# A change to a kernel

A Trainium2 kernel in raw Bass. Each change is traced through the code before it is run; then its result is given, and at the end why.

## The inputs

From the reference program:

~~~python
kernel_name = 'mk_seq_preln_d1_jaxref_r4_2f3dc3'
~~~

The reference program's inputs, by name, type and shape:

~~~text
L0_attn_x: float32 [32, 512, 256]
L0_attn_w1: float32 [256, 256]
L0_attn_w2: float32 [256, 256]
L0_attn_w3: float32 [256, 256]
L0_attn_conv_w: float32 [256, 1, 3]
L0_attn_conv_b: float32 [256]
L0_attn_A_w: float32 [512, 256]
L0_attn_A_b: float32 [512]
L0_attn_B_w: float32 [512, 256]
L0_attn_B_b: float32 [512]
L0_attn_C_w: float32 [256, 512]
L0_attn_C_b: float32 [256]
L0_attn_D_w: float32 [256, 256]
L0_attn_D_b: float32 [256]
L0_attn_dl_w: float32 [512, 256]
L0_attn_dl_b: float32 [512]
L0_ffn_weight: float32 [256, 256]
L0_ffn_ln_gamma: float32 [256]
L0_ffn_ln_beta: float32 [256]
~~~

## The kernel

This version passes the check below. Parts that the changes do not touch are left out, as marked.

~~~python
from contextlib import ExitStack
import numpy as np
import concourse.bass as bass
from concourse import mybir
P = 128
F32 = mybir.dt.float32
F32R = mybir.dt.float32r
ALU = mybir.AluOpType
ACT = mybir.ActivationFunctionType
AX = mybir.AxisListType
LN_EPS = 1e-5
FFN_LN_EPS = 1e-3
# ... lines 13 to 28 left out
def build(nc, x, w1T, w2T, w3T, dlT, AT, BT, CT, DT, ffn_w, columns, gamma_row, beta_row, out):
    B, L, D = x.shape
    H = dlT.shape[1]
    CD = D // P
    HD = H // P
    TT = L // P
    XW = D + 2
# ... lines 36 to 40 left out
    with ExitStack() as ctx:
        def sb(name, shape, dt=F32):
            return ctx.enter_context(nc.sbuf_tensor(name, shape, dt))
        def sem(name):
            return ctx.enter_context(nc.semaphore(name))
        NAMES = [("w1", CD, D), ("dl", CD, H), ("A", CD, H), ("B", CD, H), ("C", HD, D), ("D", CD, D), ("w2", CD, D),
                 ("w3", CD, D)]
        w_hi = {n: sb(f"{n}_hi", [P, k, o], F32R) for n, k, o in NAMES}
        w_lo = {n: sb(f"{n}_lo", [P, k, o], F32R) for n, k, o in NAMES}
        wq = sb("wq", [P, CD, D], F32R)
        ident = sb("ident", [P, P])
        ident_r = sb("ident_r", [P, P], F32R)
        ones = sb("ones", [P, P])
        neg_half = sb("neg_half", [P, TT])
        cols = sb("cols", [P, n_cols])
        cd_b = sb("cd_b", [P, CD])
        g_row = sb("g_row", [P, D])
        b_row = sb("b_row", [P, D])
        hi_run = sb("hi_run", [P, TT, D])
        lo_run = sb("lo_run", [P, TT, D])
        scal = sb("scal", [P, 16])
        x_in = sb("x_in", [P, 2, TT, D])
# ... lines 63 to 69 stand in the diff
        xs = sb("xs", [P, CD, L])
        xs_hi = sb("xs_hi", [P, 2, CD, L], F32R)
        xs_lo = sb("xs_lo", [P, 2, CD, L], F32R)
        temps = sb("temps", [P, 10 * L])
        def temp(k):
            return temps[:, k * 2 * L:(k + 1) * 2 * L].rearrange("p (r l) -> p r l", r=2)
        softp, delta, cumul, gated, hsum = temp(0), temp(1), temp(2), temp(3), temp(4)
        h_hi = sb("h_hi", [P, 2, HD, L], F32R)
        h_lo = sb("h_lo", [P, 2, HD, L], F32R)
        s_buf = sb("s_buf", [P, CD, L])
        s_hi = sb("s_hi", [P, CD, L], F32R)
        s_lo = sb("s_lo", [P, CD, L], F32R)
        gate = sb("gate", [P, CD, L])
        z_buf = sb("z_buf", [P, CD, L])
        z_hi = sb("z_hi", [P, CD, L], F32R)
        z_lo = sb("z_lo", [P, CD, L], F32R)
        x1 = sb("x1", [P, 2, TT, XW])
        x1_stat = sb("x1_stat", [P, TT, 6])
        x1_mv = sb("x1_mv", [P, TT, 2])
        x1_tmp = sb("x1_tmp", [P, 2, TT])
        x1n = sb("x1n", [P, TT, D])
        stage_at, raw = 0, {}
        for name, k, o in NAMES:
            if name == "C":
                raw[name] = x1n[:, :, :].rearrange("p t d -> p (t d)").rearrange("p (k o) -> p k o", k=k)
# ... lines 95 to 98 left out
        raw_ffn = s_buf
        R1 = 4
        x1_in = temps[:, 0:R1 * TT * XW].rearrange("p (r t d) -> p r t d", r=R1, t=TT)
        xn2 = x_in
        xc = [z_buf, gate]
        q_hi, q_lo = xs_hi, xs_lo
        y_out = [xn, x1n]
        hb = ctx.enter_context(nc.psum_tensor("hidden_banks", [P, 6, L], F32))
        mb = ctx.enter_context(nc.psum_tensor("misc_banks", [P, 2, L], F32))
        d_x = [sem(f"d_x{r}") for r in range(2)]
        d_store = [sem(f"d_store{r}") for r in range(2)]
        d_x1 = [sem(f"d_x1_{r}") for r in range(4)]
        d_out = [sem(f"d_out{r}") for r in range(2)]
        d_res = sem("d_res")
# ... lines 113 to 135 stand in the diff
            return cols[:, col_at[name] + m:col_at[name] + m + 1]
        def wait(eng, s, value):
            if isinstance(value, int) and value <= 0:
                return
            eng.wait_ge(s, value)
        def nth(n, r, slots):
            return 16 // slots * (n - r) + 16
        def hold(eng):
            eng.sem_inc(held, 1)
        def run_steps(eng, step):
            for t in range(4):
                step(t, t % 2, t < B, 0 <= t - 1 < B, t >= 2, t >= 3)
            with eng.Fori(2, B // 2 - 1) as i:
                for u in range(2):
                    step(2 * i + u, u, True, True, True, True)
            for t in range(B - 2, B + 2):
                step(t, t % 2, t < B, t - 1 < B, True, True)
        block = ctx.enter_context(nc.Block())
# ... lines 154 to 160 stand in the diff
            for name, _, _ in NAMES:
                sp.dma_start(raw[name], w_dram[name].rearrange("(k p) o -> p k o", p=P)).then_inc(d_w[name], 16)
                if name == "w1":
                    sp.dma_start(cols[:, :], columns).then_inc(d_cols, 16)
                    sp.dma_start(x_in[:, 1, :, :], x_v[1]).then_inc(d_x[1], 16)
            sp.dma_start(raw_ffn[:, :, 0:D], ffn_w.rearrange("(k p) o -> p k o", p=P)).then_inc(d_wf, 16)
            sp.dma_start(g_row[:, :], gamma_row.partition_broadcast(P)).then_inc(d_rows, 16)
            sp.dma_start(b_row[:, :], beta_row.partition_broadcast(P)).then_inc(d_rows, 16)
            def step(t, u, front, hidden, back, back_before):
                if front and not (isinstance(t, int) and t + 2 >= B):
                    load_x(t + 2, u)
                if back:
                    n = t - 2
                    wait(sp, v_x1, 2 * n)
                    sp.dma_start(x_res[:, :, :], x_v[bass.ds(n, 1)].rearrange("o p t d -> (o p) t d")).then_inc(d_res, 16)
                    sp.wait_ge(g_x1stat, n + 1)
                    sp.dma_start(scratch[bass.ds(n, 1)].rearrange("o p f -> (o p) f"),
                                 x1[:, u, :, :].rearrange("p t d -> p (t d)")).then_inc(d_store[u], 16)
# ... lines 179 to 187 left out
            def load_x1(n, r):
                wait(sp, q_fin, 2 * (n - R1) + 2)
                sp.dma_start(x1_in[:, r, :, :].rearrange("p t d -> p (t d)"),
                             scratch[bass.ds(n, 1)].rearrange("o p f -> (o p) f")).then_inc(d_x1[r], 16)
            def store(n, r):
                sp.wait_ge(q_fin, 2 * n + 2)
                sp.dma_start(out_v[bass.ds(n, 1)].rearrange("o p t d -> (o p) t d"), y_out[r][:, :, :]).then_inc(d_out[r], 16)
            sp.wait_ge(g_hlo, HD * B)
            sp.wait_ge(a_hhi, HD * B)
            for r in range(2):
                sp.wait_ge(d_store[r], nth(B - 2 + r, r, 2))
# ... lines 199 to 203 left out
            with sp.Fori(2, B // 4) as i:
# ... lines 205 to 207 left out
            for n in range(B - R1, B):
                store(n, n % 2)
            for r in range(2):
                sp.wait_ge(d_out[r], nth(B - 2 + r, r, 2))
        @block.tensor
        def _(pe):
            def product(bank, name, m, x_hi, x_lo, first=True, last=True):
                kt = w_hi[name].shape[1]
                for k in range(kt):
                    hi = w_hi[name][:, k, m * P:(m + 1) * P]
                    lo = w_lo[name][:, k, m * P:(m + 1) * P]
                    pe.matmul(bank, hi, x_hi[:, k, :], start=(first and k == 0), stop=False)
# ... lines 220 to 260 stand in the diff
                    pe.wait_ge(a_hhi, HD * n + HD)
                    pe.wait_ge(g_hlo, HD * n + HD)
                    if front:
# ... lines 264 to 281 stand in the diff
                    pe.wait_ge(v_xnlo, CD * t + CD)
                    for m in range(CD):
                        if back:
# ... lines 285 to 310 stand in the diff
            pe.wait_ge(v_init, 3)
            run_steps(pe, step)
            pe.wait_ge(v_chain, 1)
            pe.transpose(hb[0:1, 0, 0:P], scal[:, 1:2], ident[:, :]).then_inc(p_small, 1)
            pe.wait_ge(v_chain, 2)
            pe.matmul(hb[:, 1, 0:1], ones[0:1, :], scal[0:1, 2:3], start=True, stop=True).then_inc(p_small, 1)
            def y_bank(r, half):
                return hb[:, 4 + half, :] if r == 0 else mb[:, half, :]
            def transposes(n, r):
                pe.wait_ge(q_norm, n + 1)
                wait(pe, q_evac, CD * (n - 1))
                for c in range(CD):
                    for i in range(TT):
                        done = pe.transpose(hb[:, 2 * r + c, i * P:(i + 1) * P], xn2[:, r, i, c * P:(c + 1) * P], ident[:, :])
                    done.then_inc(q_T, 1)
            def projection(n, r):
                pe.wait_ge(q_lo0, n + 1)
                pe.wait_ge(q_lo1, n + 1)
                wait(pe, q_fin, 2 * (n - 1))
                for i in range(TT):
                    acc = y_bank(r, i // 2)[:, (i % 2) * D:(i % 2 + 1) * D]
                    tok = slice(i * P, (i + 1) * P)
                    for k in range(CD):
                        pe.matmul(acc, q_hi[:, r, k, tok], wq[:, k, :], start=(k == 0), stop=False)
                        done = pe.matmul(acc, q_lo[:, r, k, tok], wq[:, k, :], start=False, stop=(k == CD - 1))
                    if i % 2 == 1:
                        done.then_inc(q_y, 1)
# ... lines 338 to 341 left out
                projection(n, n)
            with pe.Fori(1, B // 2 - 1) as i:
                for u in range(2):
                    transposes(2 * i + u + 1, 1 - u)
                    projection(2 * i + u, u)
            transposes(B - 1, 1)
            projection(B - 2, 0)
            projection(B - 1, 1)
# ... lines 350 to 363 stand in the diff
                act.activation(cumul[:, j % 2, :], cumul[:, j % 2, :], ACT.Exp, scale=-1.0).then_inc(a_decay, 1)
            def hidden_hi(n, r, j):
                act.wait_ge(v_h, HD * n + j + 1)
# ... lines 367 to 419 stand in the diff
                        act.wait_ge(p_w1, CD * t + c + 1)
                        wait(act, v_xslo, CD * t)
                        if first and t == 0:
                            act.wait_ge(d_cols, 16)
                        act.activation(xs[:, c, :], mb[:, c, :], ACT.Identity, scale=col("conv_w1", c),
# ... lines 425 to 452 stand in the diff
                    act.wait_ge(q_T, CD * n + c + 1)
                    wait(act, q_lo1, n - 1)
                    wait(act, q_lo0, n - 1)
                    act.activation(xc[r][:, c, :], hb[:, 2 * r + c, :], ACT.Identity, scale=scal[:, 6 + c:7 + c],
                                   bias=scal[:, 8 + c:9 + c]).then_inc(q_evac, 1)
            def split_hi(n, r):
                wait(act, q_y, 2 * (n - 1))
                for c in range(CD):
# ... lines 461 to 466 left out
            with act.Fori(1, B // 2 - 1) as i:
                for u in range(2):
                    split_hi(2 * i + u, u)
                    evacuate(2 * i + u + 1, 1 - u)
            split_hi(B - 2, 0)
            evacuate(B - 1, 1)
            split_hi(B - 1, 1)
        @block.vector
        def _(dve):
            def raw_f32(ap):
# ... lines 477 to 483 stand in the diff
                dve.wait_ge(v_xstat, 2 * n + 1)
                hold(dve)
# ... lines 486 to 504 stand in the diff
            dve.tensor_copy(ident_r[:, :], ident[:, :]).then_inc(v_init, 1)
            dve.wait_ge(d_wf, 16)
            dve.tensor_reduce(scal[:, 0:1], raw_ffn[:, :, 0:D], AX.XY, ALU.add, apply_absolute_value=True).then_inc(v_init, 1)
            dve.wait_ge(p_small, 1)
            dve.tensor_scalar(scal[:, 3:4], hb[:, 5, 0:1], 1.0 / (D * D), None, ALU.mult).then_inc(v_chain_w, 1)
            dve.wait_ge(v_chain_w, 1)
            dve.tensor_scalar(scal[:, 4:5], scal[:, 3:4], Q_EPS, None, ALU.add).then_inc(v_chain_w, 1)
            dve.wait_ge(v_chain_w, 2)
# ... lines 513 to 515 left out
            dve.tensor_scalar(wf, wf, scal[:, 5:6], ROUND_MAGIC, ALU.mult, ALU.add).then_inc(v_chain_w, 1)
            dve.wait_ge(v_chain_w, 4)
            dve.tensor_scalar(wf, wf, ROUND_MAGIC, 1.0, ALU.subtract, ALU.min).then_inc(v_chain_w, 1)
            dve.wait_ge(v_chain_w, 5)
            dve.tensor_scalar(wq[:, :, :], wf, -1.0, None, ALU.max).then_inc(v_init, 1)
            for k, (name, _, _) in enumerate(NAMES[4:]):
                split_weight(k + 4, name)
            dve.wait_ge(d_cols, 16)
            dve.tensor_tensor(cd_b[:, :], cols[:, col_at["C_b"]:col_at["C_b"] + CD],
                              cols[:, col_at["D_b"]:col_at["D_b"] + CD], ALU.add).then_inc(v_init, 1)
            dve.memset(hi_run[:, :, :], -BIG)
            dve.memset(lo_run[:, :, :], BIG).then_inc(v_init, 1)
            def cap(n, j):
# ... lines 529 to 557 stand in the diff
                    dve.wait_ge(v_init, 5)
                else:
                    dve.wait_ge(v_ext, n)
                dve.tensor_tensor(hi_run[:, :, :], hi_run[:, :, :], x1n[:, :, :], ALU.max)
# ... lines 562 to 600 stand in the diff
                        dve.scalar_tensor_tensor(out=xs[:, c, 1:L], in0=mb[:, c, 0:L - 1], scalar=col("conv_w0", c),
                                                 in1=xs[:, c, 1:L], op0=ALU.mult, op1=ALU.add).then_inc(v_tap, 1)
# ... lines 603 to 619 stand in the diff
                    for half in range(2):
                        dve.wait_ge(p_mix, 2 * n + half + 1)
                        dve.tensor_tensor(x1[:, u, 2 * half:2 * half + 2, 0:D], x_res[:, 2 * half:2 * half + 2, :],
                                          mb[:, half, :].rearrange("p (t d) -> p t d", t=2), ALU.add).then_inc(v_x1, 1)
                    wait(dve, g_x1stat, n)
                    for i in range(TT):
                        if i % 2 == 0:
                            dve.wait_ge(v_x1, 2 * n + i // 2 + 1)
                        done = dve.bn_stats(x1_stat[:, i, :], x1[:, u, i, 0:D])
                    done.then_inc(v_x1st, 1)
                    dve.wait_ge(v_x1st, 2 * n + 1)
                    hold(dve)
                    for i in range(TT):
                        done = dve.bn_aggr(x1_mv[:, i, :], x1_stat[:, i, :])
                    done.then_inc(v_x1st, 1)
            run_steps(dve, step)
            extrema(B - 1)
# ... lines 637 to 641 left out
            dve.wait_ge(v_ext, B)
# ... lines 643 to 662 left out
            def normalise(n, r, r4):
                dve.wait_ge(d_x1[r4], nth(n, r4, 4))
                wait(dve, q_T, CD * (n - 1))
                for i in range(TT):
                    done = dve.tensor_scalar(xn2[:, r, i, :], x1_in[:, r4, i, 0:D], x1_in[:, r4, i, D:D + 1],
# ... lines 668 to 676 left out
            def finish(n, r, r4):
                wait(dve, d_out[r], nth(n - 2, r, 2))
                for half in range(2):
                    dve.wait_ge(q_y, 2 * n + half + 1)
                    src = hb[:, 4 + half, :] if r == 0 else mb[:, half, :]
                    dve.scalar_tensor_tensor(out=y_out[r][:, 2 * half:2 * half + 2, :], in0=src.rearrange("p (t d) -> p t d", t=2),
                                             scalar=scal[:, 13:14], in1=x1_in[:, r4, 2 * half:2 * half + 2, 0:D],
                                             op0=ALU.mult, op1=ALU.add).then_inc(q_fin, 1)
# ... lines 685 to 695 left out
            with dve.Fori(1, B // 4 - 1) as i:
                for u4 in range(4):
                    step2(4 * i + u4, u4 % 2, u4, True, True)
            for t in range(B - 4, B):
                step2(t, t % 2, t % 4, True, t + 1 < B)
            finish(B - 1, 1, 3)
        @block.gpsimd
        def _(pool):
            chain = [0]
            def chained(ins):
                chain[0] += 1
                ins.then_inc(g_chain_0, 1)
                pool.wait_ge(g_chain_0, chain[0])
            chained(pool.memset(ident[:, :], 0.0))
            chained(pool.memset(ones[:, :], 1.0))
# ... lines 711 to 723 stand in the diff
                pool.tensor_scalar(x1_tmp[:, 0, :], x1_mv[:, :, 1], 1.0 + FFN_LN_EPS, LN_EPS * FFN_LN_EPS,
                                   ALU.mult, ALU.add).then_inc(g_x1a, 1)
                pool.tensor_scalar(x1_tmp[:, 1, :], x1_mv[:, :, 0], -1.0, 0.0, ALU.mult, ALU.add).then_inc(g_x1a, 1)
                pool.wait_ge(g_x1a, 2 * n + 2)
                wait(pool, d_store[r], nth(n - 2, r, 2))
                wait(pool, a_x1n, n - 1)
                pool.tensor_tensor(x1[:, r, :, D], x1_tmp[:, 0, :], neg_half[:, :], ALU.pow).then_inc(g_x1b, 1)
                pool.wait_ge(g_x1b, n + 1)
                pool.tensor_tensor(x1[:, r, :, D + 1], x1_tmp[:, 1, :], x1[:, r, :, D], ALU.mult).then_inc(g_x1stat, 1)
            def hidden_lo(n, r, j):
                pool.wait_ge(a_hhi, HD * n + j + 1)
                if j == 0:
# ... lines 736 to 742 stand in the diff
                if back:
                    hidden_lo(n, u, HD - 1)
                if hidden:
# ... lines 746 to 752 stand in the diff
                        pool.wait_ge(a_zhi, CD * n + m + 1)
                        pool.tensor_tensor(z_lo[:, m, :], z_buf[:, m, :], z_hi[:, m, :].bitcast(F32),
                                           ALU.subtract).then_inc(g_zlo, 1)
                if hidden:
                    hidden_lo(t - 1, 1 - u, 2)
                if back:
                    x1_rstd_of(n, u)
            run_steps(pool, step)
            def split_lo(n, r):
                pool.wait_ge(q_hi_s, CD * n + 1)
                pool.tensor_tensor(q_lo[:, r, 0, :], xc[r][:, 0, :], q_hi[:, r, 0, :].bitcast(F32),
                                   ALU.subtract).then_inc(q_lo0, 1)
            with pool.Fori(0, B // 2) as i:
                for u in range(2):
                    split_lo(2 * i + u, u)
def kernel(**inputs):
# ... lines 769 to 771 left out
    D, H = a["attn_w1"].shape[0], a["attn_A_w"].shape[0]
# ... lines 773 to 778 left out
    where, _ = column_layout(D, H)
# ... lines 780 to 791 left out
~~~

## The check

Each version is built for the chip and then run in the instruction-level simulator with its race detector on. The run must end, and the outputs must be finite and agree with the reference within bounds. A version can fail by a data race, a semaphore race, a deadlock, NaN or inf, wrong values, a read of memory that it has not written, or a refusal by the build. The simulator fills memory that was never written with NaN and refuses most reads of bytes that still belong to an earlier tile.

## Change 1, to the kernel above

~~~diff
--- before.py
+++ after.py
@@ -63,7 +63,8 @@
         x_res = sb("x_res", [P, TT, D])
         x_stat = sb("x_stat", [P, TT, 6])
         x_mv = sb("x_mv", [P, TT, 2])
-        x_rstd = sb("x_rstd", [P, TT])
+        x_tmp = sb("x_tmp", [P, 2, TT])
+        x_norm = sb("x_norm", [P, 2, TT])
         xn = sb("xn", [P, TT, D])
         xn_hi = sb("xn_hi", [P, CD, L], F32R)
         xn_lo = sb("xn_lo", [P, CD, L], F32R)
@@ -113,23 +114,23 @@
         d_w = {n: sem(f"d_w_{n}") for n, _, _ in NAMES}
         d_wf, d_cols, d_rows = sem("d_wf"), sem("d_cols"), sem("d_rows")
         g_const = sem("g_const")
-        g_xrstd, g_hlo, g_zlo, g_x1stat, g_chain = (sem(n) for n in ("g_xrstd", "g_hlo", "g_zlo", "g_x1stat", "g_chain"))
+        g_xrstd, g_hlo, g_zlo, g_x1stat = (sem(n) for n in ("g_xrstd", "g_hlo", "g_zlo", "g_x1stat"))
         a_whi = sem("a_whi")
-        a_xnhi, a_tap, a_xs, a_xshi = (sem(n) for n in ("a_xnhi", "a_tap", "a_xs", "a_xshi"))
+        a_xn, a_xnhi, a_tap, a_xs, a_xshi = (sem(n) for n in ("a_xn", "a_xnhi", "a_tap", "a_xs", "a_xshi"))
         a_exp, a_ln, a_decay, a_hhi = (sem(n) for n in ("a_exp", "a_ln", "a_decay", "a_hhi"))
         a_s, a_shi, a_gate, a_zhi, a_x1n = (sem(n) for n in ("a_s", "a_shi", "a_gate", "a_zhi", "a_x1n"))
-        p_xT, p_w1, p_prod, p_ssm, p_gate, p_mix, p_small = (
-            sem(n) for n in ("p_xT", "p_w1", "p_prod", "p_ssm", "p_gate", "p_mix", "p_small"))
+        p_xT, p_w1, p_dl, p_A, p_B, p_ssm, p_gate, p_mix, p_small = (
+            sem(n) for n in ("p_xT", "p_w1", "p_dl", "p_A", "p_B", "p_ssm", "p_gate", "p_mix", "p_small"))
         v_init, v_wlo = sem("v_init"), sem("v_wlo")
-        v_xstat, v_xn, v_xnlo, v_tap, v_conv, v_xslo = (
-            sem(n) for n in ("v_xstat", "v_xn", "v_xnlo", "v_tap", "v_conv", "v_xslo"))
+        v_xstat, v_xnlo, v_tap, v_conv, v_xslo = (
+            sem(n) for n in ("v_xstat", "v_xnlo", "v_tap", "v_conv", "v_xslo"))
         v_cap, v_delta, v_da, v_cum, v_gated, v_h = (
             sem(n) for n in ("v_cap", "v_delta", "v_da", "v_cum", "v_gated", "v_h"))
         v_slo, v_z, v_x1, v_x1st, v_ext, v_chain = (
             sem(n) for n in ("v_slo", "v_z", "v_x1", "v_x1st", "v_ext", "v_chain"))
         held = sem("held")
         v_chain_w, v_chain_g = sem("v_chain_w"), sem("v_chain_g")
-        g_chain_0, g_x1a, g_x1b = sem("g_chain_0"), sem("g_x1a"), sem("g_x1b")
+        g_chain_0, g_xa, g_xb, g_x1a, g_x1b = (sem(n) for n in ("g_chain_0", "g_xa", "g_xb", "g_x1a", "g_x1b"))
         q_norm, q_T, q_evac, q_clip, q_hi_s, q_lo0, q_lo1, q_y, q_fin = (
             sem(n) for n in ("q_norm", "q_T", "q_evac", "q_clip", "q_hi", "q_lo0", "q_lo1", "q_y", "q_fin"))
         def col(name, m):
@@ -154,7 +155,7 @@
         @block.sync
         def _(sp):
             def load_x(n, r):
-                wait(sp, v_xn, n - 1)
+                wait(sp, a_xn, n - 1)
                 sp.dma_start(x_in[:, r, :, :], x_v[bass.ds(n, 1)].rearrange("o p t d -> (o p) t d")).then_inc(d_x[r], 16)
             sp.dma_start(x_in[:, 0, :, :], x_v[0]).then_inc(d_x[0], 16)
             w_dram = {"w1": w1T, "dl": dlT, "A": AT, "B": BT, "C": CT, "D": DT, "w2": w2T, "w3": w3T}
@@ -220,41 +221,28 @@
                     pe.matmul(bank, hi, x_lo[:, k, :], start=False, stop=False)
                     done = pe.matmul(bank, lo, x_hi[:, k, :], start=False, stop=(last and k == kt - 1))
                 return done
-            def hidden_products(n, u, j, which):
+            def hidden_product(n, u, j, k):
                 q = HD * n + j
-                xh, xl = xs_hi[:, 1 - u], xs_lo[:, 1 - u]
-                for k in which:
-                    if k == 0:
-                        if j == 0:
-                            pe.wait_ge(v_xslo, CD * n + CD)
-                        wait(pe, v_delta, q - 1)
-                    elif k == 1:
-                        wait(pe, v_da, q - 1)
-                    else:
-                        wait(pe, v_gated, q - 1)
-                    product(hb[:, 3 * (j % 2) + k, :], ("dl", "A", "B")[k], j, xh, xl).then_inc(p_prod, 1)
-            def step(t, u, front, hidden, back, back_before):
-                first = isinstance(t, int)
-                if hidden:
-                    if first and t == 1:
-                        pe.wait_ge(v_wlo, 4)
-                    hidden_products(t - 1, u, 0, (0, 1, 2))
-                if front:
-                    pe.wait_ge(v_xn, t + 1)
-                    if first and t == 0:
-                        pe.wait_ge(g_const, 1)
-                    if back_before:
-                        pe.wait_ge(v_x1, 2 * (t - 2))
-                    else:
-                        wait(pe, v_conv, CD * t)
-                    for c in range(CD):
-                        for i in range(TT):
-                            done = pe.transpose(mb[:, c, i * P:(i + 1) * P], xn[:, i, c * P:(c + 1) * P], ident[:, :])
-                        done.then_inc(p_xT, 1)
-                if hidden:
-                    hidden_products(t - 1, u, 1, (0, 1, 2))
-                if back:
-                    n = t - 2
+                if (j, k) == (0, 0):
+                    pe.wait_ge(v_xslo, CD * n + CD)
+                wait(pe, (v_delta, v_da, v_gated)[k], q - 1)
+                product(hb[:, 3 * (j % 2) + k, :], ("dl", "A", "B")[k], j, xs_hi[:, 1 - u], xs_lo[:, 1 - u]).then_inc(
+                    (p_dl, p_A, p_B)[k], 1)
+            def transpose_x(t, first, back_before):
+                pe.wait_ge(a_xn, t + 1)
+                if first and t == 0:
+                    pe.wait_ge(g_const, 1)
+                if back_before:
+                    pe.wait_ge(v_x1, 2 * (t - 2))
+                else:
+                    wait(pe, v_conv, CD * t)
+                for c in range(CD):
+                    for i in range(TT):
+                        done = pe.transpose(mb[:, c, i * P:(i + 1) * P], xn[:, i, c * P:(c + 1) * P], ident[:, :])
+                    done.then_inc(p_xT, 1)
+            def ssm_product(t, u, m, first, front):
+                n = t - 2
+                if m == 0:
                     if first and t == 2:
                         pe.wait_ge(v_wlo, len(NAMES))
                         pe.wait_ge(v_init, 1)
@@ -264,18 +252,58 @@
                         pe.wait_ge(v_xnlo, CD * t + CD)
                     else:
                         pe.wait_ge(v_x1, 2 * n)
-                    for m in range(CD):
-                        product(mb[:, m, :], "D", m, xs_hi[:, u], xs_lo[:, u], last=False)
-                        product(mb[:, m, :], "C", m, h_hi[:, u], h_lo[:, u], first=False).then_inc(p_ssm, 1)
-                if hidden:
-                    hidden_products(t - 1, u, 2, (0, 1))
-                if back:
-                    pe.wait_ge(v_slo, CD * n + CD)
+                product(mb[:, m, :], "D", m, xs_hi[:, u], xs_lo[:, u], last=False)
+                product(mb[:, m, :], "C", m, h_hi[:, u], h_lo[:, u], first=False).then_inc(p_ssm, 1)
+            def mix(t, front):
+                n = t - 2
+                pe.wait_ge(a_zhi, CD * n + CD)
+                pe.wait_ge(g_zlo, CD * n + CD)
+                for i in range(TT):
+                    if front and i % 2 == 0:
+                        pe.wait_ge(v_conv, CD * t + i // 2 + 1)
+                    acc = mb[:, i // 2, (i % 2) * D:(i % 2 + 1) * D]
+                    tok = slice(i * P, (i + 1) * P)
+                    for k in range(CD):
+                        pe.matmul(acc, z_hi[:, k, tok], w_hi["w3"][:, k, :], start=(k == 0), stop=False)
+                        pe.matmul(acc, z_hi[:, k, tok], w_lo["w3"][:, k, :], start=False, stop=False)
+                        pe.matmul(acc, z_lo[:, k, tok], w_hi["w3"][:, k, :], start=False, stop=(k == CD - 1))
+                    for k in range(CD):
+                        part = mb[:, i // 2, (i % 2) * D + k * P:(i % 2) * D + (k + 1) * P]
+                        pe.matmul(part, s_hi[:, k, tok], ident_r[:, :], start=False, stop=True, skip_group_check=True)
+                        done = pe.matmul(part, s_lo[:, k, tok], ident_r[:, :], start=False, stop=True,
+                                         skip_group_check=True)
+                    if i % 2 == 1:
+                        done.then_inc(p_mix, 1)
+            def step(t, u, front, hidden, back, back_before):
+                first = isinstance(t, int)
+                n = t - 1
+                if hidden:
+                    if first and t == 1:
+                        pe.wait_ge(v_wlo, 4)
+                    hidden_product(n, u, 0, 0)
+                    hidden_product(n, u, 0, 1)
+                if front:
+                    transpose_x(t, first, back_before)
+                if hidden:
+                    hidden_product(n, u, 1, 0)
+                    hidden_product(n, u, 0, 2)
+                    hidden_product(n, u, 1, 1)
+                if back:
+                    ssm_product(t, u, 0, first, front)
+                if hidden:
+                    hidden_product(n, u, 1, 2)
+                if back:
+                    ssm_product(t, u, 1, first, front)
+                if hidden:
+                    hidden_product(n, u, 2, 0)
+                    hidden_product(n, u, 2, 1)
+                    hidden_product(n, u, 3, 0)
+                if back:
+                    pe.wait_ge(v_slo, CD * (t - 2) + CD)
                     for m in range(CD):
                         product(mb[:, m, :], "w2", m, s_hi, s_lo).then_inc(p_gate, 1)
                 if hidden:
-                    hidden_products(t - 1, u, 2, (2,))
-                    hidden_products(t - 1, u, 3, (0,))
+                    hidden_product(n, u, 2, 2)
                 if front:
                     if first and t == 0:
                         pe.wait_ge(v_wlo, 1)
@@ -285,26 +313,10 @@
                             pe.wait_ge(a_gate, CD * (t - 2) + m + 1)
                         product(mb[:, m, :], "w1", m, xn_hi, xn_lo).then_inc(p_w1, 1)
                 if hidden:
-                    hidden_products(t - 1, u, 3, (1, 2))
-                if back:
-                    pe.wait_ge(a_zhi, CD * n + CD)
-                    pe.wait_ge(g_zlo, CD * n + CD)
-                    for i in range(TT):
-                        if front and i % 2 == 0:
-                            pe.wait_ge(v_conv, CD * t + i // 2 + 1)
-                        acc = mb[:, i // 2, (i % 2) * D:(i % 2 + 1) * D]
-                        tok = slice(i * P, (i + 1) * P)
-                        for k in range(CD):
-                            pe.matmul(acc, z_hi[:, k, tok], w_hi["w3"][:, k, :], start=(k == 0), stop=False)
-                            pe.matmul(acc, z_hi[:, k, tok], w_lo["w3"][:, k, :], start=False, stop=False)
-                            pe.matmul(acc, z_lo[:, k, tok], w_hi["w3"][:, k, :], start=False, stop=(k == CD - 1))
-                        for k in range(CD):
-                            part = mb[:, i // 2, (i % 2) * D + k * P:(i % 2) * D + (k + 1) * P]
-                            pe.matmul(part, s_hi[:, k, tok], ident_r[:, :], start=False, stop=True, skip_group_check=True)
-                            done = pe.matmul(part, s_lo[:, k, tok], ident_r[:, :], start=False, stop=True,
-                                             skip_group_check=True)
-                        if i % 2 == 1:
-                            done.then_inc(p_mix, 1)
+                    hidden_product(n, u, 3, 1)
+                    hidden_product(n, u, 3, 2)
+                if back:
+                    mix(t, front)
             pe.wait_ge(v_init, 2)
             pe.wait_ge(g_const, 1)
             pe.matmul(hb[:, 5, 0:1], ones[:, :], scal[:, 0:1], start=True, stop=True).then_inc(p_small, 1)
@@ -350,14 +362,16 @@
         @block.scalar
         def _(act):
             act.preload_act_table_set(EXP_LN_TABLE)
-            for name, _, _ in NAMES:
+            def split_hi_of(name):
                 act.wait_ge(d_w[name], 16)
                 act.activation(w_hi[name][:, :, :], raw[name], ACT.Copy).then_inc(a_whi, 1)
-            def hidden_in(n, j):
+            split_hi_of(NAMES[0][0])
+            def exp_u(n, j):
                 q = HD * n + j
-                act.wait_ge(p_prod, 3 * q + 1)
+                act.wait_ge(p_dl, q + 1)
                 act.activation(softp[:, j % 2, :], hb[:, 3 * (j % 2), :], ACT.Exp, bias=col("dl_b", j)).then_inc(a_exp, 1)
-                act.wait_ge(v_cap, q + 1)
+            def ln_1p(n, j):
+                act.wait_ge(v_cap, HD * n + j + 1)
                 act.activation(softp[:, j % 2, :], softp[:, j % 2, :], ACT.Ln, bias=1.0).then_inc(a_ln, 1)
             def decay(n, j):
                 act.wait_ge(v_cum, HD * n + j + 1)
@@ -367,53 +381,74 @@
                 if j == 0:
                     wait(act, p_ssm, CD * (n - 1))
                 act.activation(h_hi[:, r, j, :], hsum[:, j % 2, :], ACT.Copy).then_inc(a_hhi, 1)
+            def normalise_x(n, r):
+                act.wait_ge(g_xrstd, n + 1)
+                wait(act, p_xT, CD * n)
+                for i in range(TT):
+                    done = act.activation(xn[:, i, :], x_in[:, r, i, :], ACT.Identity, scale=x_norm[:, 0, i:i + 1],
+                                          bias=x_norm[:, 1, i:i + 1])
+                done.then_inc(a_xn, 1)
+            def normalise_x1(n, r):
+                act.wait_ge(g_x1stat, n + 1)
+                wait(act, v_ext, n)
+                for i in range(TT):
+                    done = act.activation(x1n[:, i, :], x1[:, r, i, 0:D], ACT.Identity,
+                                          scale=x1[:, r, i, D:D + 1], bias=x1[:, r, i, D + 1:D + 2])
+                done.then_inc(a_x1n, 1)
+            def ssm_out(n, m, first):
+                act.wait_ge(p_ssm, CD * n + m + 1)
+                wait(act, p_mix, 2 * n)
+                if first:
+                    act.wait_ge(v_init, 4)
+                act.activation(s_hi[:, m, :], mb[:, m, :], ACT.Identity, bias=cd_b[:, m:m + 1]).then_inc(a_shi, 1)
+                act.activation(s_buf[:, m, :], mb[:, m, :], ACT.Identity, bias=cd_b[:, m:m + 1]).then_inc(a_s, 1)
+            normalise_x(0, 0)
+            for k, (name, _, _) in enumerate(NAMES):
+                if k > 0:
+                    split_hi_of(name)
             def step(t, u, front, hidden, back, back_before):
                 first = isinstance(t, int)
+                n = t - 1
                 if hidden:
                     if first and t == 1:
                         act.wait_ge(v_wlo, len(NAMES))
-                    hidden_in(t - 1, 0)
+                    exp_u(n, 0)
                 if back:
                     hidden_hi(t - 2, u, HD - 1)
+                if hidden:
+                    ln_1p(n, 0)
                 if front:
                     for c in range(CD):
                         act.wait_ge(p_xT, CD * t + c + 1)
                         wait(act, p_w1, CD * t)
                         act.activation(xn_hi[:, c, :], mb[:, c, :], ACT.Copy).then_inc(a_xnhi, 1)
                 if hidden:
-                    decay(t - 1, 0)
+                    exp_u(n, 1)
+                    decay(n, 0)
+                    ln_1p(n, 1)
                 if back_before:
-                    n = t - 3
-                    act.wait_ge(g_x1stat, n + 1)
-                    if first and t == 3:
-                        act.wait_ge(v_wlo, len(NAMES))
-                    wait(act, v_ext, n)
-                    for i in range(TT):
-                        done = act.activation(x1n[:, i, :], x1[:, 1 - u, i, 0:D], ACT.Identity,
-                                              scale=x1[:, 1 - u, i, D:D + 1], bias=x1[:, 1 - u, i, D + 1:D + 2])
-                    done.then_inc(a_x1n, 1)
-                if hidden:
-                    hidden_in(t - 1, 1)
-                    hidden_hi(t - 1, 1 - u, 0)
-                    decay(t - 1, 1)
-                if back:
-                    n = t - 2
-                    for m in range(CD):
-                        act.wait_ge(p_ssm, CD * n + m + 1)
-                        wait(act, p_mix, 2 * n)
-                        if first and t == 2:
-                            act.wait_ge(v_init, 4)
-                        act.activation(s_buf[:, m, :], mb[:, m, :], ACT.Identity, bias=cd_b[:, m:m + 1]).then_inc(a_s, 1)
-                        act.activation(s_hi[:, m, :], mb[:, m, :], ACT.Identity, bias=cd_b[:, m:m + 1]).then_inc(a_shi, 1)
-                if hidden:
-                    hidden_in(t - 1, 2)
-                    hidden_hi(t - 1, 1 - u, 1)
-                    decay(t - 1, 2)
+                    normalise_x1(t - 3, 1 - u)
+                if hidden:
+                    hidden_hi(n, 1 - u, 0)
+                    decay(n, 1)
+                if back:
+                    ssm_out(t - 2, 0, first and t == 2)
+                if front and not (first and t + 1 >= B):
+                    normalise_x(t + 1, 1 - u)
+                if back:
+                    ssm_out(t - 2, 1, False)
+                if hidden:
+                    exp_u(n, 2)
+                    ln_1p(n, 2)
+                    hidden_hi(n, 1 - u, 1)
+                    exp_u(n, 3)
+                    ln_1p(n, 3)
+                    decay(n, 2)
                 if front or back:
                     act.preload_act_table_set(SILU_TABLE)
                 if back:
                     for m in range(CD):
-                        act.wait_ge(p_gate, CD * n + m + 1)
+                        act.wait_ge(p_gate, CD * (t - 2) + m + 1)
                         act.activation(gate[:, m, :], mb[:, m, :], ACT.Silu).then_inc(a_gate, 1)
                 if front:
                     for c in range(CD):
@@ -425,28 +460,23 @@
                                        bias=col("conv_b", c)).then_inc(a_tap, 1)
                 if back:
                     for m in range(CD):
-                        act.wait_ge(v_z, CD * n + m + 1)
+                        act.wait_ge(v_z, CD * (t - 2) + m + 1)
                         act.activation(z_hi[:, m, :], z_buf[:, m, :], ACT.Copy).then_inc(a_zhi, 1)
                 if front:
                     for c in range(CD):
                         act.wait_ge(v_conv, CD * t + c + 1)
                         act.activation(xs[:, c, :], xs[:, c, :], ACT.Silu).then_inc(a_xs, 1)
+                    for c in range(CD):
                         act.wait_ge(a_xs, CD * t + c + 1)
                         wait(act, p_ssm, CD * (t - 1))
                         act.activation(xs_hi[:, u, c, :], xs[:, c, :], ACT.Copy).then_inc(a_xshi, 1)
                 if front or back:
                     act.preload_act_table_set(EXP_LN_TABLE)
                 if hidden:
-                    hidden_in(t - 1, 3)
-                    hidden_hi(t - 1, 1 - u, 2)
-                    decay(t - 1, 3)
+                    hidden_hi(n, 1 - u, 2)
+                    decay(n, 3)
             run_steps(act, step)
-            act.wait_ge(g_x1stat, B)
-            act.wait_ge(v_ext, B - 1)
-            for i in range(TT):
-                done = act.activation(x1n[:, i, :], x1[:, 1, i, 0:D], ACT.Identity,
-                                      scale=x1[:, 1, i, D:D + 1], bias=x1[:, 1, i, D + 1:D + 2])
-            done.then_inc(a_x1n, 1)
+            normalise_x1(B - 1, 1)
             act.wait_ge(v_chain, 4)
             def evacuate(n, r):
                 for c in range(CD):
@@ -477,7 +507,7 @@
                 return ap.bitcast(F32)
             def x_statistics(n, r):
                 dve.wait_ge(d_x[r], nth(n, r, 2))
-                wait(dve, v_xn, n)
+                wait(dve, g_xrstd, n)
                 for i in range(TT):
                     done = dve.bn_stats(x_stat[:, i, :], x_in[:, r, i, :])
                 done.then_inc(v_xstat, 1)
@@ -486,19 +516,11 @@
                 for i in range(TT):
                     done = dve.bn_aggr(x_mv[:, i, :], x_stat[:, i, :])
                 done.then_inc(v_xstat, 1)
-            def x_normalise(n, r):
-                dve.wait_ge(g_xrstd, n + 1)
-                wait(dve, p_xT, CD * n)
-                for i in range(TT):
-                    done = dve.tensor_scalar(xn[:, i, :], x_in[:, r, i, :], x_mv[:, i, 0:1], x_rstd[:, i:i + 1],
-                                             ALU.subtract, ALU.mult)
-                done.then_inc(v_xn, 1)
             x_statistics(0, 0)
             def split_weight(k, name):
                 dve.wait_ge(a_whi, k + 1)
                 dve.tensor_tensor(w_lo[name][:, :, :], raw[name], raw_f32(w_hi[name][:, :, :]), ALU.subtract).then_inc(v_wlo, 1)
             split_weight(0, "w1")
-            x_normalise(0, 0)
             for k, (name, _, _) in enumerate(NAMES[1:4]):
                 split_weight(k + 1, name)
             dve.wait_ge(g_const, 1)
@@ -529,29 +551,36 @@
                 q = HD * n + j
                 dve.wait_ge(a_exp, q + 1)
                 dve.tensor_scalar(softp[:, j % 2, :], softp[:, j % 2, :], EXP_CAP, None, ALU.min).then_inc(v_cap, 1)
-            def decay_exponent(n, j):
+            def delta_of(n, j):
                 q = HD * n + j
                 dve.wait_ge(a_ln, q + 1)
                 dve.scalar_tensor_tensor(out=delta[:, j % 2, :], in0=hb[:, 3 * (j % 2), :], scalar=col("dl_b", j),
                                          in1=softp[:, j % 2, :], op0=ALU.add, op1=ALU.max).then_inc(v_delta, 1)
-                dve.wait_ge(p_prod, 3 * q + 2)
+            def delta_A(n, j):
+                q = HD * n + j
+                dve.wait_ge(p_A, q + 1)
                 dve.wait_ge(v_delta, q + 1)
                 dve.scalar_tensor_tensor(out=delta[:, j % 2, :], in0=hb[:, 3 * (j % 2) + 1, :], scalar=col("A_b", j),
                                          in1=delta[:, j % 2, :], op0=ALU.add, op1=ALU.mult).then_inc(v_da, 1)
-                dve.wait_ge(v_da, q + 1)
+            def decay_sum(n, j):
+                dve.wait_ge(v_da, HD * n + j + 1)
                 dve.tensor_tensor_scan(out=cumul[:, j % 2, :], data0=delta[:, j % 2, :], data1=delta[:, j % 2, :],
                                        initial=0.0, op0=ALU.add, op1=ALU.bypass).then_inc(v_cum, 1)
-            def hidden_state(n, j):
+            def gated_B(n, j):
                 q = HD * n + j
-                dve.wait_ge(p_prod, 3 * q + 3)
+                dve.wait_ge(p_B, q + 1)
                 dve.wait_ge(a_decay, q + 1)
                 wait(dve, a_hhi, q - 1)
                 wait(dve, g_hlo, q - 1)
                 dve.scalar_tensor_tensor(out=gated[:, j % 2, :], in0=hb[:, 3 * (j % 2) + 2, :], scalar=col("B_b", j),
                                          in1=cumul[:, j % 2, :], op0=ALU.add, op1=ALU.mult).then_inc(v_gated, 1)
-                dve.wait_ge(v_gated, q + 1)
+            def hidden_state(n, j):
+                dve.wait_ge(v_gated, HD * n + j + 1)
                 dve.tensor_tensor_scan(out=hsum[:, j % 2, :], data0=gated[:, j % 2, :], data1=gated[:, j % 2, :],
                                        initial=0.0, op0=ALU.add, op1=ALU.bypass).then_inc(v_h, 1)
+            def split_s(n, m):
+                dve.wait_ge(a_s, CD * n + m + 1)
+                dve.tensor_tensor(s_lo[:, m, :], s_buf[:, m, :], raw_f32(s_hi[:, m, :]), ALU.subtract).then_inc(v_slo, 1)
             def extrema(n):
                 dve.wait_ge(a_x1n, n + 1)
                 if isinstance(n, int) and n == 0:
@@ -562,39 +591,56 @@
                 dve.tensor_tensor(lo_run[:, :, :], lo_run[:, :, :], x1n[:, :, :], ALU.min).then_inc(v_ext, 1)
             def step(t, u, front, hidden, back, back_before):
                 last = isinstance(t, int) and t + 1 >= B
-                if hidden:
-                    cap(t - 1, 0)
+                n = t - 1
+                if back:
+                    gated_B(t - 2, HD - 1)
+                if hidden:
+                    cap(n, 0)
                 if back:
                     hidden_state(t - 2, HD - 1)
                 if hidden:
-                    decay_exponent(t - 1, 0)
+                    delta_of(n, 0)
                 if front:
                     for c in range(CD):
                         dve.wait_ge(a_xnhi, CD * t + c + 1)
+                        if c == 1 and hidden:
+                            delta_A(n, 0)
                         dve.tensor_tensor(xn_lo[:, c, :], mb[:, c, :], raw_f32(xn_hi[:, c, :]), ALU.subtract).then_inc(v_xnlo, 1)
-                if hidden:
-                    cap(t - 1, 1)
-                    hidden_state(t - 1, 0)
-                    decay_exponent(t - 1, 1)
+                elif hidden:
+                    delta_A(n, 0)
+                if hidden:
+                    cap(n, 1)
+                    decay_sum(n, 0)
+                    delta_of(n, 1)
+                    gated_B(n, 0)
+                    delta_A(n, 1)
+                    hidden_state(n, 0)
+                    decay_sum(n, 1)
+                if front and not last:
+                    x_statistics(t + 1, 1 - u)
+                if back:
+                    split_s(t - 2, 0)
                 if back_before:
                     extrema(t - 3)
                 if back:
-                    n = t - 2
+                    split_s(t - 2, 1)
+                if hidden:
+                    cap(n, 2)
+                    gated_B(n, 1)
+                    delta_of(n, 2)
+                    hidden_state(n, 1)
+                    delta_A(n, 2)
+                    cap(n, 3)
+                    decay_sum(n, 2)
+                if back:
                     for m in range(CD):
-                        dve.wait_ge(a_shi, CD * n + m + 1)
-                        dve.tensor_tensor(s_lo[:, m, :], s_buf[:, m, :], raw_f32(s_hi[:, m, :]), ALU.subtract).then_inc(v_slo, 1)
-                if hidden:
-                    cap(t - 1, 2)
-                    hidden_state(t - 1, 1)
-                    decay_exponent(t - 1, 2)
-                if front and not last:
-                    x_statistics(t + 1, 1 - u)
-                if back:
-                    for m in range(CD):
-                        dve.wait_ge(a_gate, CD * n + m + 1)
-                        wait(dve, g_zlo, CD * n)
-                        wait(dve, a_zhi, CD * n)
+                        dve.wait_ge(a_gate, CD * (t - 2) + m + 1)
+                        dve.wait_ge(a_s, CD * (t - 2) + m + 1)
+                        wait(dve, g_zlo, CD * (t - 2))
+                        wait(dve, a_zhi, CD * (t - 2))
                         dve.tensor_tensor(z_buf[:, m, :], gate[:, m, :], s_buf[:, m, :], ALU.mult).then_inc(v_z, 1)
+                if hidden:
+                    delta_of(n, 3)
                 if front:
                     for c in range(CD):
                         dve.wait_ge(a_tap, CD * t + c + 1)
@@ -603,17 +649,18 @@
                         dve.wait_ge(v_tap, CD * t + c + 1)
                         dve.scalar_tensor_tensor(out=xs[:, c, 0:L - 1], in0=mb[:, c, 1:L], scalar=col("conv_w2", c),
                                                  in1=xs[:, c, 0:L - 1], op0=ALU.mult, op1=ALU.add).then_inc(v_conv, 1)
+                if hidden:
+                    delta_A(n, 3)
+                    gated_B(n, 2)
+                    decay_sum(n, 3)
+                    hidden_state(n, 2)
+                if front:
                     for c in range(CD):
                         dve.wait_ge(a_xshi, CD * t + c + 1)
                         dve.tensor_tensor(xs_lo[:, u, c, :], xs[:, c, :], raw_f32(xs_hi[:, u, c, :]),
                                           ALU.subtract).then_inc(v_xslo, 1)
-                if hidden:
-                    cap(t - 1, 3)
-                    hidden_state(t - 1, 2)
-                    decay_exponent(t - 1, 3)
-                if front and not last:
-                    x_normalise(t + 1, 1 - u)
-                if back:
+                if back:
+                    n = t - 2
                     dve.wait_ge(d_res, 16 * n + 16)
                     wait(dve, d_store[u], nth(n - 2, u, 2))
                     wait(dve, a_x1n, n - 1)
@@ -711,13 +758,16 @@
             chained(pool.memset(neg_half[:, :], -0.5))
             pool.affine_select(out=ident[:, :], in_=ident[:, :], compare_op=ALU.not_equal, fill=1.0, base=0,
                                pattern=[[-1, P]], channel_multiplier=1).then_inc(g_const, 1)
-            def x_rstd_of(n):
+            def x_norm_of(n):
                 pool.wait_ge(v_xstat, 2 * n + 2)
-                wait(pool, v_xn, n)
+                wait(pool, a_xn, n)
                 hold(pool)
-                pool.tensor_scalar(x_rstd[:, :], x_mv[:, :, 1], LN_EPS, None, ALU.add).then_inc(g_chain, 1)
-                pool.wait_ge(g_chain, n + 1)
-                pool.tensor_tensor(x_rstd[:, :], x_rstd[:, :], neg_half[:, :], ALU.pow).then_inc(g_xrstd, 1)
+                pool.tensor_scalar(x_tmp[:, 0, :], x_mv[:, :, 1], LN_EPS, None, ALU.add).then_inc(g_xa, 1)
+                pool.tensor_scalar(x_tmp[:, 1, :], x_mv[:, :, 0], -1.0, 0.0, ALU.mult, ALU.add).then_inc(g_xa, 1)
+                pool.wait_ge(g_xa, 2 * n + 2)
+                pool.tensor_tensor(x_norm[:, 0, :], x_tmp[:, 0, :], neg_half[:, :], ALU.pow).then_inc(g_xb, 1)
+                pool.wait_ge(g_xb, n + 1)
+                pool.tensor_tensor(x_norm[:, 1, :], x_tmp[:, 1, :], x_norm[:, 0, :], ALU.mult).then_inc(g_xrstd, 1)
             def x1_rstd_of(n, r):
                 pool.wait_ge(v_x1st, 2 * n + 2)
                 hold(pool)
@@ -736,7 +786,7 @@
                     wait(pool, p_ssm, CD * (n - 1))
                 pool.tensor_tensor(h_lo[:, r, j, :], hsum[:, j % 2, :], h_hi[:, r, j, :].bitcast(F32),
                                    ALU.subtract).then_inc(g_hlo, 1)
-            x_rstd_of(0)
+            x_norm_of(0)
             def step(t, u, front, hidden, back, back_before):
                 last = isinstance(t, int) and t + 1 >= B
                 n = t - 2
@@ -746,7 +796,7 @@
                     hidden_lo(t - 1, 1 - u, 0)
                     hidden_lo(t - 1, 1 - u, 1)
                 if front and not last:
-                    x_rstd_of(t + 1)
+                    x_norm_of(t + 1)
                 if back:
                     wait(pool, p_mix, 2 * n)
                     for m in range(CD):
~~~

### Trace

1. The diff in order, no judgement:
 - Buffers: `x_rstd` [P,TT] goes; `x_tmp` and `x_norm` [P,2,TT] arrive.
 - Semaphores: `v_xn`, `g_chain`, `p_prod` go; `a_xn`, `p_dl`, `p_A`, `p_B`, `g_xa`, `g_xb` arrive.
 - SP: `load_x` waits on `a_xn`.
 - PE: hidden products are issued singly over the `hb` banks; transposes, ssm products and mix become functions on `mb`, interleaved anew.
 - ACT: `split_hi_of`, `exp_u`/`ln_1p`, `normalise_x` (x_in to xn), `normalise_x1`, `ssm_out` (s_hi before s_buf); new step order.
 - DVE: `x_statistics` waits on `g_xrstd`; `x_normalise` is removed; `decay_exponent` is split into `delta_of`, `delta_A`, `decay_sum`; `hidden_state` into `gated_B` and the scan; `split_s`; new order.
 - Pool: `x_norm_of` replaces `x_rstd_of`, at the same places in its program.

2. Space: 4 floats per partition for `x_rstd` become 16 in two buffers. The growth is 48 bytes, so no sum is needed.

3. Can Pool overwrite `x_tmp` or `x_norm` while in use? For n, Pool first does `wait(pool, a_xn, n)`. ACT reached `a_xn` = n only after `g_xrstd` >= n, the last increment of the former Pool chain. The scalar ops are followed by `pool.wait_ge(g_xa, 2 * n + 2)` and the pow by `g_xb`, so each read follows a completed write. `x_mv` is rewritten by DVE only after `wait(dve, g_xrstd, n)`; that wait covers both of its readers. `x_norm[:, 0, i:i+1]` is a legal [P,1] pointer operand for an ACTIVATE.

4. Is `x_in` reloaded too soon? `load_x(t + 2, u)` waits `a_xn` >= t + 1, the count ACT gives after reading image t. `xn` is rewritten after `wait(act, p_xT, CD * n)`, both transposes of the former image. Both are covered.

5. `split_s` waits only on `a_s` but reads `s_hi`. On ACT the `s_hi` copy is issued first and the `s_buf` copy second; the Trainium skill's PSUM page describes the ScalarE queue as strict FIFO. That states the queue's order without spelling out write visibility, so it leaves a small doubt here. The second copy is also the last reader of `mb[:, m]`, and `v_slo` gates the w2 product into that bank. The old form waited on `a_shi` while reading the earlier-written `s_buf`, the mirror of this.

6. `hb` reuse: the product for q waits on `v_delta`, `v_da` or `v_gated` >= q - 1, so tile q - 2 was consumed. For q = 6 that is count 5, meaning index 4 is done, the same bank parity. `exp_u` reads bank k = 0 before `ln_1p`, and `delta_of` waits on `a_ln`, so ACT and DVE do not meet there.

7. DVE reuse of the two-slot temporaries: `gated_B(n, 2)` comes after `hidden_state(n, 0)`; `delta_of(n, 3)` after `decay_sum(n, 1)`; `decay_sum(n, 3)` after `gated_B(n, 1)`. `hsum` is rewritten after `gated_B` waited for `a_hhi` and `g_hlo` >= q - 1.

8. Startup. DVE's `x_statistics(0, 0)` waits on `d_x[0]` = 16 and ends with `v_xstat` 2. Pool's `x_norm_of(0)` gives `g_xrstd` 1. ACT splits w1, then `normalise_x(0, 0)` gives `a_xn` 1. No cycle.

9. Step t = 0 (front only). PE transposes on `a_xn` 1; ACT makes `xn_hi`, then calls `normalise_x(1, 1)`, waiting on `g_xrstd` >= 2. DVE runs `x_statistics(1, 1)` after `xn_lo`, with `g_xrstd` 1 already met. Pool has no back or hidden work in this step and goes to `x_norm_of(1)`, whose `wait(pool, a_xn, 1)` is met. `g_xrstd` becomes 2 and ACT continues.

10. Step t = 1, u = 1, front and hidden true, n = 0 on ACT. The ACT order is: `exp_u(0,0)`, `ln_1p(0,0)`, two `xn_hi` copies, `exp_u(0,1)`, `decay(0,0)`, `ln_1p(0,1)`, `hidden_hi(0,0,0)`, `decay(0,1)`, then `normalise_x(2, 0)`, and only later `exp_u(0,2)`, `ln_1p(0,2)`, `hidden_hi(0,0,1)`. Up to `decay(0,1)` DVE feeds it: `cap(0,0)`, `delta_of`, `xn_lo`, `delta_A`, `cap(0,1)`, `decay_sum(0,0)`, `delta_of(0,1)`, `gated_B(0,0)`, `delta_A(0,1)`, `hidden_state(0,0)`, `decay_sum(0,1)`. PE's P10, P02 and P11 stand ahead of anything blocked. `a_hhi` reaches 1.

11. What does `normalise_x(2, 0)` need? `act.wait_ge(g_xrstd, n + 1)` is `g_xrstd` >= 3, from Pool's `x_norm_of(2)`. The statistics are not the problem: DVE's `x_statistics(2, 0)` follows `decay_sum(0,1)` and needs only `g_xrstd` 2 and the DMA for image 2, released by `a_xn` >= 1.

12. Pool at t = 1 runs, in printed order, `hidden_lo(t - 1, 1 - u, 0)`, `hidden_lo(t - 1, 1 - u, 1)`, then `if front and not last: x_norm_of(t + 1)`. The second call begins with `pool.wait_ge(a_hhi, HD * n + j + 1)`, with n = 0 and j = 1: `a_hhi` >= 2. The only increment to 2 is ACT's `hidden_hi(0, 0, 1)`, which stands behind `normalise_x(2, 0)` on the same queue.

13. Could anything else release it? `g_xrstd` is incremented only at the end of `x_norm_of`, and `a_hhi` only in `hidden_hi`. ACT waits for 3 with the value at 2; Pool waits for 2 with the value at 1. Both are in-order instruction streams. The old `x_normalise(t + 1, 1 - u)` ran on DVE near the end of the step, after `hidden_state(t - 1, 2)`, and ACT never waited on `g_xrstd`, so Pool's order was harmless. The cycle is closed and independent of timing.

14. Remaining places: a middle trip would repeat the cycle with `a_hhi` >= HD*(t-1)+2 against `g_xrstd` >= t+2. At the last image `normalise_x` is skipped by `t + 1 >= B`, but it is not reached. The other waits of t = 1 add no earlier block.

15. Forecast: the `s_hi` ordering is the only doubtful access and step 5 leaves it minor. The ACT/Pool cycle is certain on every schedule in the second step, so the kernel should stop there with no output stored.

Verdict before the run: it deadlocks (chance of passing: 2 in 100).

### Result

The version deadlocked.

~~~text
DeadlockException: Deadlock detected!
simulate(): machine quiescent with 19 timeline(s) still parked — deadlock:
  Core 0: ACT waits for PL, PL waits for ACT.
  The program has branches, so an instruction said to be still to come may never run.
  Core 0: ACT is stuck at I-2254 (EventSemaphore, just before kernel.py:388): g_xrstd (Sem123) is 2 and must be >= 3. PL I-4556 (TensorTensor, kernel.py:770) would add 1, but comes 5 instructions after I-4547, where PL is stuck; 5 more instructions would add to it.
  Core 0: PL is stuck at I-4547 (TensorTensor, kernel.py:787): a_hhi (Sem136) is 1 and must be >= 2. A
~~~

## Trying a fix

Steps 11 to 13 found this fault: ACT stuck with `g_xrstd` 2 of 3 is `normalise_x(2, 0)`; PL stuck with `a_hhi` 1 of 2 is `hidden_lo(0, 0, 1)`, ahead of `x_norm_of(2)`. Pool must give the norm before that wait. The message is cut after PL's line.

~~~diff
--- before.py
+++ after.py
@@ -795,7 +795,8 @@
                 if hidden:
                     hidden_lo(t - 1, 1 - u, 0)
-                    hidden_lo(t - 1, 1 - u, 1)
                 if front and not last:
                     x_norm_of(t + 1)
+                if hidden:
+                    hidden_lo(t - 1, 1 - u, 1)
                 if back:
                     wait(pool, p_mix, 2 * n)
~~~

`x_norm_of(t + 1)` now follows only `hidden_lo` of index 0, whose `hidden_hi` precedes `normalise_x` on ACT, and statistics that DVE issues after `decay_sum(n, 1)`. DVE needs index 1 of `g_hlo` only at `gated_B(n, 3)` in the next step, so the delayed call closes no new cycle. No buffer or count changes. The remaining risk is a later fault, hidden so far, in the new interleaving, such as the `s_hi` read behind `a_s`. Chance of passing: 88 in 100.

The patched version passed the check.

The pass confirms the reorder in the simulator; the patched version was not run on a chip. It cures the cycle, keeps the change, and gives up only running `hidden_lo` of index 1 before the norm. "Pool must" is too strong: ACT could call `normalise_x` after `hidden_hi(n, 1 - u, 1)`. "Follows only" index 0 is false where `back` holds: `hidden_lo(n, u, HD - 1)` also precedes.

## Why change 1 failed

The deciding rule, that neither queue passes a blocked wait, is the strict FIFO that the Trainium skill's PSUM page gives for ScalarE and GpSimdE. With these waits a chip would hang too; not run.

The trace in hindsight. The forecast was right, by the real cause. Steps 10 to 13 decided it, and they hold: the ACT order up to `normalise_x(2, 0)`, then Pool's order. The middle-trip formula of step 14 gives the printed values at t = 1 as well. Step 5 left a doubt about `split_s` reading `s_hi` after a wait on `a_s` alone; the patched version keeps those lines and passes, so the simulator accepts them, which settles nothing about the chip.

To carry over. When a consumer moves to another engine or earlier in the step, check at its new place whether the engine that produces for it must first pass a wait that depends, directly or through a third engine, on something the consumer's engine issues only later.
